# A change to a kernel

A Trainium2 kernel in raw Bass. Each change is traced through the code before it is run; then its result is given, and at the end why.

## The inputs

From the reference program:

~~~python
kernel_name = 'mk_xattn_ffn_d4_seqx_r8_cc7b8e'
~~~

The reference program's inputs, by name, type and shape:

~~~text
x: float32 [4, 256, 256]
ctx_2048: float32 [4, 256, 256]
mask_BxS2_ik0: int32 [4, 256]
mask_1xSxS2_ff0: float32 [1, 256, 256]
L0_xattn_Wq: float32 [256, 256]
L0_xattn_bq: float32 [256]
L0_xattn_Wk: float32 [256, 256]
L0_xattn_bk: float32 [256]
L0_xattn_Wv: float32 [256, 256]
L0_xattn_bv: float32 [256]
L0_xattn_Wo: float32 [256, 256]
L0_xattn_bo: float32 [256]
L0_xattn_ln_gamma: float32 [256]
L0_xattn_ln_beta: float32 [256]
L0_xattn_residual_scale: float32 []
L0_ffn_w_gate: float32 [256, 8]
L0_ffn_W1: float32 [8, 256, 128]
L0_ffn_b1: float32 [8, 128]
L0_ffn_W2: float32 [8, 128, 256]
L0_ffn_b2: float32 [8, 256]
L1_xattn_Wq: float32 [256, 2048]
L1_xattn_bq: float32 [2048]
L1_xattn_Wk: float32 [256, 512]
L1_xattn_bk: float32 [512]
L1_xattn_Wv: float32 [256, 512]
L1_xattn_bv: float32 [512]
L1_xattn_Wo: float32 [2048, 256]
L1_xattn_qn_w: float32 [128]
L1_xattn_kn_w: float32 [128]
L1_ffn_W_up: float32 [1024, 256]
L1_ffn_b_up: float32 [1024]
L1_ffn_W_down: float32 [128, 1024]
L1_ffn_b_down: float32 [128]
L1_ffn_W_q: float32 [1024, 128]
L1_ffn_keys: float32 [8, 45, 2, 64]
L1_ffn_down_embed: float32 [2048, 128]
L1_ffn_up_embed: float32 [2048, 256]
L2_xattn_Wi: float32 [768, 16]
L2_xattn_bi: float32 [16]
L2_xattn_Wf: float32 [768, 16]
L2_xattn_bf: float32 [16]
L2_xattn_ln_scale: float32 [256]
L2_ffn_gate_w: float32 [8, 256]
L2_ffn_gate_b: float32 [8]
L2_ffn_expert_bias: float32 [8]
L2_ffn_w_gate_up: float32 [8, 704, 256]
L2_ffn_w_down: float32 [8, 256, 352]
L3_ffn_gate_w: float32 [64, 256]
L3_ffn_gate_bias: float32 [64]
L3_ffn_w_up_shared: float32 [256, 512]
L3_ffn_w_down_shared: float32 [512, 256]
L3_ffn_w1_experts: float32 [64, 256, 128]
L3_ffn_w2_experts: float32 [64, 128, 256]
~~~

## The kernel

This version passes the check below. Parts that the changes do not touch are left out, as marked.

~~~python
from contextlib import ExitStack
import concourse.bass as bass
from concourse import mybir
ALU = mybir.AluOpType
ACT = mybir.ActivationFunctionType
# ... lines 6 to 11 stand in the diff
NT = B * S // P
KC = D // P
TOK = B * S
HALF = 512
A_NH, A_HD = 16, 16
M_E, M_I = 8, 128
G_NH, G_NKV, G_HD = 16, 4, 128
K_UP, K_NH, K_NK, K_TOP = 1024, 8, 45, 8
K_E = K_NK * K_NK
# ... lines 21 to 23 left out
R_E, R_G, R_I, R_SH = 64, 8, 128, 512
# ... lines 25 to 28 left out
WA_N, WB_N, SC_N = 10240, 17408, 12288
class Chain:
    def __init__(self, eng, sem):
        self.eng, self.sem, self.n = eng, sem, 0
    def done(self, ins):
        self.n += 1
        ins.then_inc(self.sem, 1)
        self.eng.wait_ge(self.sem, self.n)
# ... lines 37 to 39 left out
def network(nc, w, out):
    with ExitStack() as ctx:
        def sb(name, shape, dt=F32):
            return ctx.enter_context(nc.sbuf_tensor(f"{name}_sb", shape, dt))
        def sem(name):
            return ctx.enter_context(nc.semaphore(name))
        k = Kernel()
        k.nc, k.w, k.out = nc, w, out
        k.bank = [ctx.enter_context(nc.psum_tensor(f"bank{i}", [P, 512], F32)) for i in range(8)]
        k.x = sb("x", [P, NT, D])
        k.xn = sb("xn", [P, NT, D])
        k.xnT = sb("xnT", [P, KC, TOK])
        k.ctx = sb("ctx", [P, NT, D])
# ... lines 53 to 59 stand in the diff
        k.ln_stats = sb("ln_stats", [P, NT, 6])
        k.ln_mv = sb("ln_mv", [P, NT, 2])
        k.ln_var = sb("ln_var", [P, NT])
        k.ln_std = sb("ln_std", [P, NT])
        k.ln_rstd = sb("ln_rstd", [P, NT])
        k.dve_chain = Chain(nc.vector, sem("dve_own"))
        k.act_chain = Chain(nc.scalar, sem("act_own"))
        k.pool_chain = Chain(nc.gpsimd, sem("pool_own"))
        k.l4w = sb("small_weights", [P, 680])
# ... lines 69 to 75 stand in the diff
                k.sem = lambda name, c=local, nums=nums: c.enter_context(nc.semaphore(name, num=next(nums)))
                k.clear_other = lambda eng, n=n, other=other: eng.sem_clear(other) if n else None
                k.sb = lambda name, shape, dt=F32, c=local: c.enter_context(nc.sbuf_tensor(f"{name}_sb", shape, dt))
                step(k)
        k.sem = sem
        store(k)
        assert k.stop or k.loads == LOADS
class Kernel:
    stop = None
def area(t, at, *shape):
    n = 1
    for s in shape:
        n *= s
    v = t[:, at:at + n]
    if len(shape) == 2:
        return v.rearrange("p (a b) -> p a b", b=shape[1])
    if len(shape) == 3:
        return v.rearrange("p (a b c) -> p a b c", b=shape[1], c=shape[2])
    return v
def load(eng, k, dst, src, name):
    k.loads[name] = k.loads.get(name, 0) + 1
    eng.dma_start(dst, src).then_inc(k.weights_here[name], 16)
def wait_weights(eng, k, name):
# ... lines 99 to 108 stand in the diff
def ln_sems(k, tag):
    return {n: k.sem(f"{tag}_{n}") for n in ("ln_var_ready", "ln_std_ready", "xn_ready", "xT_full", "xnT_ready")}
def ln_dve(k, s):
    dve, nc = k.dve_chain, k.nc
    for t in range(NT):
        last = nc.vector.bn_stats(k.ln_stats[:, t, :], k.x[:, t, :])
    dve.done(last)
    for t in range(NT):
        last = nc.vector.bn_aggr(k.ln_mv[:, t, :], k.ln_stats[:, t, :])
    dve.done(last)
    nc.vector.tensor_scalar(k.ln_var[:], k.ln_mv[:, :, 1], 1e-5, None, ALU.add).then_inc(s["ln_var_ready"], 1)
    nc.vector.wait_ge(s["ln_std_ready"], 1)
    dve.done(nc.vector.reciprocal(k.ln_rstd[:], k.ln_std[:]))
    for t in range(NT):
        nc.vector.tensor_scalar(k.xn[:, t, :], k.x[:, t, :], k.ln_mv[:, t, 0:1], k.ln_rstd[:, t:t + 1],
                                ALU.subtract, ALU.mult).then_inc(s["xn_ready"], 1)
def ln_act(k, s, transposed=True):
    nc = k.nc
    nc.scalar.wait_ge(s["ln_var_ready"], 1)
    nc.scalar.activation(k.ln_std[:], k.ln_var[:], ACT.Sqrt).then_inc(s["ln_std_ready"], 1)
    if transposed:
        for t in range(NT):
            nc.scalar.wait_ge(s["xT_full"], t + 1)
            nc.scalar.activation(k.xnT[:, :, t * P:(t + 1) * P],
                                 k.bank[t % 2][:, 0:D].rearrange("p (a b) -> p a b", a=KC),
                                 ACT.Copy).then_inc(s["xnT_ready"], 1)
def ln_pe(k, s):
    nc = k.nc
    for t in range(NT):
        nc.tensor.wait_ge(s["xn_ready"], t + 1)
        wait_slot(nc.tensor, s["xnT_ready"], t, 2)
        for c in range(KC):
            last = nc.tensor.transpose(k.bank[t % 2][:, c * P:(c + 1) * P], k.xn[:, t, c * P:(c + 1) * P], k.ident[:])
        last.then_inc(s["xT_full"], 1)
    nc.tensor.wait_ge(s["xnT_ready"], NT)
def start(k):
    nc, w = k.nc, k.w
    x_here, ctx_here, ident_ready = k.sem("x_here"), k.sem("ctx_here"), k.sem("ident_ready")
    cT_full, cT_ready = k.sem("cT_full"), k.sem("cT_ready")
    with nc.Block() as block:
        @block.sync
        def _(sp):
            k.clear_other(sp)
            sp.dma_start(k.x[:], w["x"]).then_inc(x_here, 16)
            sp.dma_start(k.ctx[:], w["ctx"]).then_inc(ctx_here, 16)
            l0_loads(k, sp)
            sp.wait_ge(x_here, 16)
        @block.gpsimd
        def _(pool):
            pool_chain = k.pool_chain
            pool_chain.done(nc.gpsimd.memset(k.ident[:], 0.0))
            nc.gpsimd.affine_select(out=k.ident[:], in_=k.ident[:], compare_op=ALU.not_equal, fill=1.0,
                                    base=0, pattern=[[-1, P]], channel_multiplier=1).then_inc(ident_ready, 1)
        @block.vector
        def _(dve):
            dve.wait_ge(ident_ready, 1)
            g = k.ident[:].rearrange("p (a e c) -> p a e c", e=2, c=16)
            nc.vector.tensor_reduce(k.even[:], g[:, :, 0, :], AX.XY, ALU.add)
            nc.vector.tensor_reduce(k.odd[:], g[:, :, 1, :], AX.XY, ALU.add)
        @block.tensor
        def _(pe):
            pe.wait_ge(ident_ready, 1)
            pe.wait_ge(ctx_here, 16)
            for t in range(NT):
                wait_slot(pe, cT_ready, t, 4)
                for c in range(KC):
                    last = nc.tensor.transpose(k.bank[t % 4][:, c * P:(c + 1) * P], k.ctx[:, t, c * P:(c + 1) * P],
                                               k.ident[:])
                last.then_inc(cT_full, 1)
        @block.scalar
        def _(act):
            for t in range(NT):
                act.wait_ge(cT_full, t + 1)
                nc.scalar.activation(k.ctxT[:, :, t * P:(t + 1) * P],
                                     k.bank[t % 4][:, 0:D].rearrange("p (a b) -> p a b", a=KC),
                                     ACT.Copy).then_inc(cT_ready, 1)
def store(k):
    nc = k.nc
    out_stored = k.sem("out_stored")
    with nc.Block() as block:
        @block.sync
        def _(sp):
            for name, n in k.loads.items():
                sp.wait_ge(k.weights_here[name], 16 * n)
            sp.dma_start(k.out, k.x[:]).then_inc(out_stored, 16)
            sp.wait_ge(out_stored, 16)
def l0_views(k):
    v = {n: area(k.WA, i * 512, KC, D) for i, n in enumerate(("wq", "wk", "wv", "wo"))}
    at = 2048
    for n in ("bv", "bo", "gamma", "beta"):
        v[n] = area(k.WA, at, D)
        at += D
    v["bq"], v["bk"] = area(k.WA, at, KC), area(k.WA, at + KC, KC)
    v["rs"] = area(k.WA, at + 2 * KC, 1)
    v["mask"] = area(k.WA, at + 8, NT).bitcast(I32)
    return v
def l0_loads(k, eng):
    v, w = l0_views(k), k.w
    load(eng, k, k.WA[:, 0:2048], w["l0_w"], "l0")
# ... lines 208 to 213 left out
def l0(k):
    nc, bank = k.nc, k.bank
    v = l0_views(k)
    s = ln_sems(k, "l0")
    proj_full, kT_ready, qT_ready = k.sem("l0_proj_full"), k.sem("l0_kT_ready"), k.sem("l0_qT_ready")
    v_full, v_ready = k.sem("l0_v_full"), k.sem("l0_v_ready")
    scores_full, clip_done, exp_done, pv_done = (k.sem(f"l0_{n}") for n in ("scores_full", "clip_done", "exp_done", "pv_done"))
    sums_ready, turned_full, heads_ready, hT_full, hT_ready, o_full, o_used = (
        k.sem(f"l0_{n}") for n in ("sums_ready", "turned_full", "heads_ready", "hT_full", "hT_ready", "o_full", "o_used"))
    var_ready, std_ready = k.sem("l0_var_ready"), k.sem("l0_std_ready")
    qT = area(k.SC, 0, KC, TOK)
    kT = [area(k.SC, 2048 * (1 + e), KC, TOK) for e in range(2)]
    v1 = area(k.SC, 6144, NT, A_NH, 32)
    clipped = area(k.SC, 10240, 4, 512)
    sums = area(k.WB, 7424, 4, TOK)
    hTs = k.xnT
    probs = area(k.WB, 12288, 8, 512)
    heads = k.xn
    hi = k.sb("l0_hi", [P, NT])
    z = k.sb("l0_z", [P, 6, A_NH])
    bors = k.sb("l0_bors", [P, D])
    rsc = k.sb("l0_rsc", [P, 1])
    delta = area(k.SC, 0, NT, D)
    PAIRS = B * A_NH // 2
    with nc.Block() as block:
        @block.sync
        def _(sp):
            k.clear_other(sp)
            l1_loads(k, sp)
            l4_loads(k, sp)
        @block.tensor
        def _(pe):
            wait_weights(pe, k, "l0")
            def project(g, wt, src):
                c, n = divmod(g % 4, 2)
# ... lines 249 to 252 left out
                for kc in range(KC):
                    last = nc.tensor.matmul(bank[2 + g % 2][:], wt[:, kc, c * P:(c + 1) * P],
                                            src[:, kc, n * HALF:(n + 1) * HALF], start=(kc == 0), stop=(kc == KC - 1))
# ... lines 256 to 265 left out
            for g in range(4, 8):
                project(g, v["wq"], k.xnT)
# ... lines 268 to 282 left out
            def scores(i):
                b, hp = divmod(i, A_NH // 2)
# ... lines 285 to 293 left out
            def values(i):
                b, hp = divmod(i, A_NH // 2)
# ... lines 296 to 325 left out
        def _(dve):
            chain = k.dve_chain
            wait_weights(dve, k, "l0")
            chain.done(nc.vector.tensor_scalar(hi[:], v["mask"], 0.5, 400.0, ALU.is_gt, ALU.mult))
            chain.done(nc.vector.tensor_scalar(hi[:], hi[:], -200.0, None, ALU.add))
# ... lines 331 to 334 left out
            for g in range(4):
                c, n = divmod(g, 2)
                dve.wait_ge(proj_full, g + 1)
                nc.vector.tensor_scalar(kT[0][:, c, n * HALF:(n + 1) * HALF], bank[2 + g % 2][:], v["bk"][:, c:c + 1],
                                        k.even[:], ALU.add, ALU.mult)
                nc.vector.tensor_scalar(kT[1][:, c, n * HALF:(n + 1) * HALF], bank[2 + g % 2][:], v["bk"][:, c:c + 1],
# ... lines 341 to 346 left out
            def clip(u):
                i, tc = divmod(u, 2)
# ... lines 349 to 351 left out
                nc.vector.tensor_scalar(clipped[:, u % 4, :], bank[u % 4][:], -200.0, hi[:, 2 * b + tc:2 * b + tc + 1],
                                        ALU.max, ALU.min).then_inc(clip_done, 1)
            def normalize(t):
                dve.wait_ge(turned_full, t + 1)
                src = bank[4 + t % 2][:].rearrange("p (h d) -> p h d", d=32)
                zz = [z[:, j, :] for j in range(6)]
                chain.done(nc.vector.tensor_copy(zz[0], src[:, :, A_HD]))
# ... lines 359 to 363 left out
                nc.vector.tensor_tensor(heads[:, t, :].rearrange("p (h d) -> p h d", h=A_NH), src[:, :, 0:A_HD],
# ... lines 365 to 383 left out
            nc.vector.tensor_scalar(k.ln_var[:], k.ln_mv[:, :, 1], 1e-5, None, ALU.add).then_inc(var_ready, 1)
            dve.wait_ge(std_ready, 1)
            chain.done(nc.vector.reciprocal(k.ln_rstd[:], k.ln_std[:]))
            for t in range(NT):
                last = nc.vector.tensor_scalar(delta[:, t, :], delta[:, t, :], k.ln_mv[:, t, 0:1], k.ln_rstd[:, t:t + 1],
                                               ALU.subtract, ALU.mult)
# ... lines 390 to 394 left out
        def _(act):
            wait_weights(act, k, "l0")
            ln_act(k, s)
            for g in range(4):
                c, n = divmod(g, 2)
                act.wait_ge(proj_full, 5 + g)
                nc.scalar.activation(qT[:, c, n * HALF:(n + 1) * HALF], bank[2 + g % 2][:], ACT.Identity,
                                     bias=v["bq"][:, c:c + 1]).then_inc(qT_ready, 1)
            def keep_sums(n):
                b, half = divmod(n, 2)
                act.wait_ge(pv_done, 4 * (n + 1))
                nc.scalar.activation(sums[:, 2 * half:2 * half + 2, b * S:(b + 1) * S],
                                     bank[6 + half][:].rearrange("p (c n) -> p c n", n=S), ACT.Copy).then_inc(sums_ready, 1)
            for u in range(2 * PAIRS):
                act.wait_ge(clip_done, u + 1)
                if u >= 8:
                    act.wait_ge(pv_done, (u - 8) // 2 + 1)
                nc.scalar.activation(probs[:, u % 8, :], clipped[:, u % 4, :], ACT.Exp, scale=0.25).then_inc(exp_done, 1)
                if u % 8 == 3 and u > 8:
                    keep_sums(u // 8 - 1)
            keep_sums(2 * B - 1)
            for t in range(NT):
                act.wait_ge(hT_full, t + 1)
                nc.scalar.activation(hTs[:, :, t * P:(t + 1) * P],
                                     bank[t % 2][:, 0:D].rearrange("p (a b) -> p a b", a=KC), ACT.Copy).then_inc(hT_ready, 1)
            act.wait_ge(var_ready, 1)
            nc.scalar.activation(k.ln_std[:], k.ln_var[:], ACT.Sqrt).then_inc(std_ready, 1)
# ... lines 422 to 431 left out
def softmax_dve(k, lg, prob, mx, sm, rs, sub_ready, exp_ready):
# ... lines 433 to 435 left out
    nc.vector.tensor_tensor(lg, lg, mx.unsqueeze(2).to_broadcast(shape), ALU.subtract).then_inc(sub_ready, 1)
# ... lines 437 to 440 left out
def l1(k):
    nc, bank = k.nc, k.bank
    v = l1_views(k)
    s = ln_sems(k, "l1")
    (gate_full, sub_ready, exp_ready, sub2_ready, exp2_ready, comb_ready, combT_full, combT_ready,
     up_full, gelu_done, down_full, down_used) = (
        k.sem(f"l1_{n}") for n in ("gate_full", "sub_ready", "exp_ready", "sub2_ready", "exp2_ready", "comb_ready",
                                   "combT_full", "combT_ready", "up_full", "gelu_done", "down_full", "down_used"))
    hT = area(k.SC, 0, 2, TOK)
    at = 2048
# ... lines 451 to 454 left out
    with nc.Block() as block:
        @block.sync
        def _(sp):
            k.clear_other(sp)
            l2_loads(k, sp)
        @block.tensor
        def _(pe):
# ... lines 462 to 467 left out
            last.then_inc(gate_full, 1)
            def up(e):
                for n in range(2):
# ... lines 471 to 473 left out
                        last = nc.tensor.matmul(bank[3 + g % 2][:], v["w1"][:, e, c, :], k.xnT[:, c, n * HALF:(n + 1) * HALF],
                                                start=(c == 0), stop=(c == KC - 1))
                    last.then_inc(up_full, 1)
            def down(use, lhsT, rhs):
                for j in range(4):
                    u = use + j
                    wait_slot(pe, down_used, u, 4)
# ... lines 481 to 484 left out
                    last.then_inc(down_full, 1)
# ... lines 486 to 499 left out
        def _(dve):
            chain = k.dve_chain
            ln_dve(k, s)
            dve.wait_ge(gate_full, 1)
# ... lines 504 to 509 left out
            nc.vector.tensor_tensor(comb, prob, top[:, :, 0:1].to_broadcast(shape), ALU.subtract).then_inc(sub2_ready, 1)
# ... lines 511 to 517 left out
            for u in range(4 * (M_E + 1)):
                e, j = divmod(u, 4)
                dve.wait_ge(down_full, u + 1)
                if u >= 4:
                    dve.wait_ge(down_used, u - 3)
                src = bank[down_banks[u % 4]]
                if e == 0:
                    nc.vector.tensor_tensor(k.x[:, 2 * j:2 * j + 2, :], k.x[:, 2 * j:2 * j + 2, :],
                                            src[:].rearrange("p (a b) -> p a b", b=D), ALU.add).then_inc(down_used, 1)
# ... lines 527 to 531 left out
                last.then_inc(down_used, 1)
        @block.scalar
        def _(act):
            ln_act(k, s)
            wait_weights(act, k, "l1")
            act.wait_ge(sub_ready, 1)
            nc.scalar.activation(prob, lg, ACT.Exp).then_inc(exp_ready, 1)
            act.wait_ge(sub2_ready, 1)
            nc.scalar.activation(lg, comb, ACT.Exp).then_inc(exp2_ready, 1)
            act.wait_ge(combT_full, 1)
            for n in range(2):
                nc.scalar.activation(combT[0:M_E, n * HALF:(n + 1) * HALF], bank[(7, 2)[n]][0:M_E, :], ACT.Copy
                                     ).then_inc(combT_ready, 1)
            for g in range(2 * M_E):
                e, n = divmod(g, 2)
                act.wait_ge(up_full, g + 1)
                if e >= 2:
                    act.wait_ge(down_full, 4 * e)
                nc.scalar.activation(hT[:, e % 2, n * HALF:(n + 1) * HALF], bank[3 + g % 2][:], ACT.Gelu,
                                     bias=v["b1"][:, e:e + 1]).then_inc(gelu_done, 1)
def l2_views(k):
    at = 7424
# ... lines 554 to 568 left out
def l2(k):
    nc, bank = k.nc, k.bank
    v = l2_views(k)
    s = ln_sems(k, "l2")
    (kv_full, kb_ready, v_ready, ksq_ready, kstd_ready, kn_ready, kTt_full, kT_ready,
     q_full, q_used, qss_ready, qstd_ready, qr_ready, qT_full, qT_ready,
     s_full, s_used, max_ready, exp_done, norm_done, pT_full, pT_ready, pv_full, oT_ready, o_full, o_used) = (
        k.sem(f"l2_{n}") for n in (
# ... lines 577 to 590 left out
    sq = area(k.WB, 15360, 2048)
# ... lines 592 to 596 left out
    with nc.Block() as block:
        @block.sync
        def _(sp):
            k.clear_other(sp)
            l3_loads(k, sp)
# ... lines 602 to 690 left out
        def _(dve):
# ... lines 692 to 752 left out
            dve.wait_ge(s["xT_full"], NT)
# ... lines 754 to 769 left out
        def _(act):
            act.wait_ge(ksq_ready, 1)
            nc.scalar.activation(kstd[:], kss[:], ACT.Sqrt).then_inc(kstd_ready, 1)
# ... lines 773 to 777 left out
            def queries(t):
                for j in range(4):
# ... lines 780 to 782 left out
                    nc.scalar.activation(qT[t % 2][:, 4 * j:4 * j + 4, :], bank[2][:].rearrange("p (h d) -> p h d", d=P),
                                         ACT.Copy).then_inc(qT_ready, 1)
                act.wait_ge(qss_ready, t + 1)
                nc.scalar.activation(qstd[:, t, :], qss[:, t, :], ACT.Sqrt).then_inc(qstd_ready, 1)
# ... lines 787 to 793 left out
            def turned(g):
                for tc in range(2):
# ... lines 796 to 798 left out
                    nc.scalar.activation(pT[:, g % 2, tc, :], bank[(6, 3)[tc]][:], ACT.Copy).then_inc(pT_ready, 1)
            def values(g):
# ... lines 801 to 804 left out
                nc.scalar.activation(oT[:, 4 * kv:4 * kv + 4, :], bank[7][:].rearrange("p (h d) -> p h d", d=P),
                                     ACT.Copy).then_inc(oT_ready, 1)
# ... lines 807 to 828 left out
def l3(k):
    nc, bank = k.nc, k.bank
    v = l3_views(k)
    s = ln_sems(k, "l3")
    (up_full, up_ready, priv_full, priv_ready, g_full, g_ready, sim_full, sim_used,
     top_ready, z_ready, topexp_ready, zfull, zused, s_ready, e_ready, f_done, u_ready, silu_done, acc_done, accT_full, accT_ready, o_full,
     o_used) = (
        k.sem(f"l3_{n}") for n in (
# ... lines 837 to 862 left out
    with nc.Block() as block:
        @block.sync
        def _(sp):
            k.clear_other(sp)
            w = k.w
            load(sp, k, k.WB[:, 4864:6912], w["l3_down_e"], "l3_embeds")
            load(sp, k, k.WB[:, 6912:11008], w["l3_up_e"], "l3_embeds")
        @block.tensor
        def _(pe):
# ... lines 872 to 877 left out
            for g in range(2 * UC):
# ... lines 879 to 883 left out
                last.then_inc(up_full, 1)
# ... lines 885 to 933 left out
        def _(dve):
# ... lines 935 to 939 left out
            def choose(t):
# ... lines 941 to 954 left out
                nc.vector.tensor_tensor(bexp[:, t % 2, :, :], best[:], best[:, :, 0:1].to_broadcast([P, K_NH, K_TOP]),
                                        ALU.subtract).then_inc(top_ready, 1)
# ... lines 957 to 980 left out
        def _(pool):
            pool.wait_ge(sim_used, NT)
            for i in range(NU):
                t, h = divmod(i, K_NH)
                wait_slot(pool, acc_done, i, NS)
                nc.gpsimd.tensor_tensor(ut[i % NS].rearrange("p (a b) -> p a b", b=K_NK),
                                        sim[:, t, h, :].unsqueeze(2).to_broadcast([P, K_NK, K_NK]),
                                        sim[:, t, K_NH + h, :].unsqueeze(1).to_broadcast([P, K_NK, K_NK]),
                                        ALU.add).then_inc(s_ready, 1)
        @block.scalar
        def _(act):
            wait_weights(act, k, "l3")
            ln_act(k, s)
            for g in range(2 * UC):
                c, n = divmod(g, 2)
                act.wait_ge(up_full, g + 1)
# ... lines 997 to 1012 left out
            def z_scores(t):
                for j, (c0, cn) in enumerate(ZC):
# ... lines 1015 to 1018 left out
                    nc.scalar.activation(zt[t % 2][:, c0:c0 + cn], bank[4 + u % 2][:, 0:cn], ACT.Copy).then_inc(zused, 1)
# ... lines 1020 to 1029 left out
            def turned(t):
# ... lines 1031 to 1033 left out
                for j in range(4):
                    nc.scalar.activation(accT[:, 4 * j:4 * j + 4, :], bank[j][:].rearrange("p (c n) -> p c n", n=P),
                                         ACT.Copy).then_inc(accT_ready, 1)
# ... lines 1037 to 1062 left out
def l4(k):
    nc, bank = k.nc, k.bank
    v = l4_views(k)
    s = ln_sems(k, "l4")
    (g_full, g_ready, abs_ready, exp_ready, ln_ready, em_arg, em_ready, gT_full, gT_ready, sel_ready, kE_ready, mask_ready,
     mb_full, qk_full, t_ready, d_ready, c_ready, pv_full, sums_ready, turned_full, heads_ready, var_ready, std_ready) = (
        k.sem(f"l4_{n}") for n in (
# ... lines 1070 to 1077 left out
    aT, emT = area(k.SC, 8192, NT, A_NH), area(k.SC, 8320, NT, A_NH)
    at = 8448
# ... lines 1080 to 1086 left out
    sq = k.xnT
    hmu, hvar = (area(k.SC, i * NHT, NHT) for i in range(2))
    UN = B * A_NH
    with nc.Block() as block:
        @block.sync
        def _(sp):
            k.clear_other(sp)
            load(sp, k, k.ctx[:], k.w["ctx"], "ctx_again")
            l5_loads(k, sp)
        @block.gpsimd
        def _(pool):
            chain = k.pool_chain
            chain.done(nc.gpsimd.memset(sel, 0.0))
            nc.gpsimd.affine_select(out=sel, in_=sel, compare_op=ALU.not_equal, fill=1.0, base=0,
                                    pattern=[[-1, A_NH], [0, P]], channel_multiplier=1).then_inc(sel_ready, 1)
            chain.done(nc.gpsimd.memset(cap, 0.0))
            for c0 in (0, 2 * P):
                last = nc.gpsimd.affine_select(out=cap[:, c0:c0 + P], in_=cap[:, c0:c0 + P], compare_op=ALU.is_ge, fill=-BIG,
                                               base=0, pattern=[[1, P]], channel_multiplier=-1)
            last.then_inc(mask_ready, 1)
        @block.tensor
        def _(pe):
            wait_weights(pe, k, "l4")
            ln_pe(k, s)
            for i in range(2):
                for n in range(2):
                    for c in range(6):
                        src = k.xnT if c < KC else k.ctxT
# ... lines 1115 to 1126 left out
            def scores(u):
# ... lines 1128 to 1136 left out
                nc.tensor.matmul(bank[2 + u % 4][:, S:CW], key[:, (2 * b + 1) * P:(2 * b + 2) * P],
                                 k.xnT[base:base + 32, c, b * S + P:(b + 1) * S], start=True, stop=True).then_inc(qk_full, 1)
# ... lines 1139 to 1160 left out
        def _(dve):
# ... lines 1162 to 1170 left out
            nc.vector.tensor_copy(v1[:, :, :, 0:A_HD].rearrange("p t h d -> p (t h) d"),
                                  k.ctx[:].rearrange("p t (h d) -> p (t h) d", h=A_NH)).then_inc(kE_ready, 1)
# ... lines 1173 to 1181 left out
            for b in range(B):
                bs = slice(b * S, (b + 1) * S)
# ... lines 1184 to 1188 left out
            nc.vector.tensor_copy(aT, bank[6][:, 0:NHT].rearrange("p (t h) -> p t h", h=A_NH))
# ... lines 1190 to 1192 left out
            def exponent(u):
                b, h = divmod(u, A_NH)
# ... lines 1195 to 1197 left out
                nc.vector.scalar_tensor_tensor(tb[:, u % 4, 0:S], bank[u % 2][:, 0:S], aT[:, 2 * b, h:h + 1], cap[:, 0:S],
                                               ALU.add, ALU.min)
                nc.vector.scalar_tensor_tensor(tb[:, u % 4, S:CW], bank[u % 2][:, P:S], aT[:, 2 * b + 1, h:h + 1], cap[:, S:CW],
# ... lines 1201 to 1207 left out
            def normalize(t):
                dve.wait_ge(turned_full, t + 1)
                src = bank[2 + t % 4][:].rearrange("p (h d) -> p h d", d=32)
                n = [nrm[:, j, :] for j in range(4)]
                chain.done(nc.vector.tensor_copy(n[0], src[:, :, A_HD]))
# ... lines 1213 to 1216 left out
                nc.vector.tensor_tensor(heads[:, t, :].rearrange("p (h d) -> p h d", h=A_NH), src[:, :, 0:A_HD],
# ... lines 1218 to 1229 left out
            s3 = sq[:].rearrange("p a (g d) -> p (a g) d", d=A_HD)
# ... lines 1231 to 1233 left out
            chain.done(nc.vector.tensor_tensor(h3, h3, hmu.unsqueeze(2).to_broadcast(shape), ALU.subtract))
# ... lines 1235 to 1243 left out
        def _(act):
            ln_act(k, s)
            wait_weights(act, k, "l4")
            for i in range(2):
                for n in range(2):
                    act.wait_ge(g_full, 2 * i + n + 1)
                    nc.scalar.activation((ig, fg)[i][:, n * HALF:(n + 1) * HALF], bank[2 + 2 * i + n][0:A_NH, :], ACT.Identity,
                                         bias=(v["bi"], v["bf"])[i]).then_inc(g_ready, 1)
            act.wait_ge(abs_ready, 1)
            k.act_chain.done(nc.scalar.activation(nab, nab, ACT.Exp))
            nc.scalar.activation(nab, nab, ACT.Ln, bias=1.0).then_inc(ln_ready, 1)
            act.wait_ge(em_arg, 1)
            nc.scalar.activation(em, em, ACT.Exp, scale=-1.0).then_inc(em_ready, 1)
            def keep_sums(n):
                b, half = divmod(n, 2)
                act.wait_ge(pv_full, 8 * (n + 1))
                nc.scalar.activation(sums[:, 2 * half:2 * half + 2, b * S:(b + 1) * S],
                                     bank[6 + half][:].rearrange("p (c n) -> p c n", n=S), ACT.Copy).then_inc(sums_ready, 1)
            for u in range(UN):
                act.wait_ge(t_ready, u + 1)
                nc.scalar.activation(tb[:, u % 4, :], tb[:, u % 4, :], ACT.Exp).then_inc(d_ready, 1)
                if u % 8 == 5 and u > 8:
                    keep_sums(u // 8 - 1)
            keep_sums(2 * B - 1)
            act.wait_ge(var_ready, 1)
            nc.scalar.activation(hmu, hvar, ACT.Sqrt).then_inc(std_ready, 1)
def l5_views(k):
    return {"gu": area(k.WB, 0, E_E, KC, 2 * E_I), "dn": area(k.WB, 11264, E_E, 3, D),
            "gate": area(k.l4w, 450, KC, E_E), "gate_b": area(k.l4w, 466, E_E), "bias": area(k.l4w, 474, E_E)}
def l5_loads(k, eng):
# ... lines 1274 to 1277 left out
    load(eng, k, k.WB[:, 0:11264], w["l5_gu"], "l5")
    load(eng, k, k.WB[:, 11264:17408], w["l5_dn"], "l5")
def l5(k):
    nc, bank = k.nc, k.bank
    v = l5_views(k)
    s = ln_sems(k, "l5")
    (gate_full, sub_ready, exp_ready, comb_ready, up_full, silu_ready, inter_ready, down_full, down_used) = (
        k.sem(f"l5_{n}") for n in ("gate_full", "sub_ready", "exp_ready", "comb_ready", "up_full", "silu_ready",
                                   "inter_ready", "down_full", "down_used"))
    inter = [area(k.SC, 3072 * i, 3, TOK) for i in range(2)]
# ... lines 1288 to 1291 left out
    with nc.Block() as block:
        @block.sync
        def _(sp):
            k.clear_other(sp)
            l7_loads(k, sp)
        @block.tensor
        def _(pe):
            wait_weights(pe, k, "l5")
            ln_pe(k, s)
            for t in range(NT):
                for c in range(KC):
                    last = nc.tensor.matmul(bank[4][:, t * E_E:(t + 1) * E_E], k.xnT[:, c, t * P:(t + 1) * P],
                                            v["gate"][:, c, :], start=(c == 0), stop=(c == KC - 1))
            last.then_inc(gate_full, 1)
            def up(e):
                for n in range(2):
                    for ci, (c0, m) in enumerate(E_CH):
                        q = UPS * e + 3 * n + ci
                        wait_slot(pe, inter_ready, q, 2)
                        for i in range(2):
                            for c in range(KC):
                                last = nc.tensor.matmul(bank[2 * (q % 2) + i][0:m, :], v["gu"][:, e, c, i * E_I + c0:i * E_I + c0 + m],
                                                        k.xnT[:, c, n * HALF:(n + 1) * HALF], start=(c == 0), stop=(c == KC - 1))
                            last.then_inc(up_full, 1)
            def down(e):
                for j in range(4):
                    u = 4 * e + j
                    pe.wait_ge(inter_ready, UPS * e + 3 * (j // 2 + 1))
                    wait_slot(pe, down_used, u, 4)
# ... lines 1321 to 1325 left out
                    last.then_inc(down_full, 1)
# ... lines 1327 to 1333 left out
        def _(dve):
# ... lines 1335 to 1337 left out
            def intermediate(e):
                for n in range(2):
                    for ci, (c0, m) in enumerate(E_CH):
                        q = UPS * e + 3 * n + ci
                        dve.wait_ge(silu_ready, q + 1)
                        dve.wait_ge(up_full, 2 * q + 2)
                        if e >= 2:
                            dve.wait_ge(down_full, 4 * (e - 1))
                        nc.vector.tensor_tensor(inter[e % 2][0:m, ci, n * HALF:(n + 1) * HALF], sg[0:m, q % 2, :],
                                                bank[2 * (q % 2) + 1][0:m, :], ALU.mult).then_inc(inter_ready, 1)
            shape = [P, NT, E_E]
            dve.wait_ge(gate_full, 1)
# ... lines 1350 to 1360 left out
            for e in range(E_E):
                if e + 1 < E_E:
                    intermediate(e + 1)
                for j in range(4):
                    u = 4 * e + j
                    dve.wait_ge(down_full, u + 1)
                    if u >= 4:
                        dve.wait_ge(down_used, u - 3)
# ... lines 1369 to 1372 left out
                    last.then_inc(down_used, 1)
        @block.scalar
        def _(act):
            ln_act(k, s)
            act.wait_ge(sub_ready, 1)
            nc.scalar.activation(prob, lg, ACT.Exp).then_inc(exp_ready, 1)
            for q in range(UPS * E_E):
                m = E_CH[q % 3][1]
                act.wait_ge(up_full, 2 * q + 1)
                wait_slot(act, inter_ready, q, 2)
                nc.scalar.activation(sg[0:m, q % 2, :], bank[2 * (q % 2)][0:m, :], ACT.Silu).then_inc(silu_ready, 1)
def l6(k):
    nc, bank = k.nc, k.bank
    s = ln_sems(k, "l6")
    wq_ready, xq_ready, amT_full, dg_ready, bc_full, T_full, T_ready, o_full, o_used, identb_ready = (
        k.sem(f"l6_{n}") for n in ("wq_ready", "xq_ready", "amT_full", "dg_ready", "bc_full", "T_full", "T_ready",
# ... lines 1389 to 1394 left out
    xT = area(k.SC, 7168, 1024).bitcast(BF16).rearrange("p (c n) -> p c n", c=KC)
# ... lines 1396 to 1400 left out
    def quantize(chain, src, scale, dst, ready):
        chain.done(nc.vector.tensor_tensor(scaled.rearrange("p (b d) -> p b d", d=P), src,
# ... lines 1403 to 1406 left out
        nc.vector.tensor_tensor(dst, scaled, magic, ALU.subtract).then_inc(ready, 1)
        nc.vector.wait_ge(ready, 1)
    with nc.Block() as block:
        @block.sync
        def _(sp):
            k.clear_other(sp)
        @block.vector
        def _(dve):
# ... lines 1415 to 1417 left out
            chain.done(nc.vector.tensor_reduce(am, k.ctx[:].rearrange("p t (c d) -> p (t c) d", d=P), AX.X, ALU.max,
# ... lines 1419 to 1427 left out
            quantize(chain, k.ctx[:].rearrange("p t (c d) -> p (t c) d", d=P), rw, wq_b.rearrange("p t d -> p (t d)"), wq_ready)
# ... lines 1429 to 1452 left out
        def _(pe):
            pe.wait_ge(identb_ready, 1)
            nc.tensor.transpose(bank[2][0:NB, 0:P], am, k.ident[:]).then_inc(amT_full, 1)
            pe.wait_ge(dg_ready, 1)
            nc.tensor.matmul(bank[3][:, 0:NB], ones[0:NB, :], dg[0:NB, :], start=True, stop=True).then_inc(bc_full, 1)
            for i, (q, ready) in enumerate(((wq_b, wq_ready), (xq_b, xq_ready))):
                pe.wait_ge(ready, 1)
                for t in range(NT):
                    u = NT * i + t
                    wait_slot(pe, T_ready, u, 2)
                    for c in range(KC):
                        last = nc.tensor.transpose(bank[u % 2][:].bitcast(BF16)[:, c * P:(c + 1) * P], q[:, t, c * P:(c + 1) * P],
                                                   identb)
                    last.then_inc(T_full, 1)
            pe.wait_ge(T_ready, 2 * NT)
            for t in range(NT):
                wait_slot(pe, o_used, t, 2)
                b = t // 2
                for c in range(KC):
                    last = nc.tensor.matmul(bank[4 + t % 2][:, c * D:(c + 1) * D], xT[:, c, t * P:(t + 1) * P],
                                            wT[:, c, b * S:(b + 1) * S], start=True, stop=True)
                last.then_inc(o_full, 1)
        @block.scalar
        def _(act):
            for u in range(2 * NT):
                if u == NT:
                    ln_act(k, s, transposed=False)
                i, t = divmod(u, NT)
                act.wait_ge(T_full, u + 1)
                nc.scalar.activation((wT, xT)[i][:, :, t * P:(t + 1) * P],
                                     bank[u % 2][:].bitcast(BF16)[:, 0:D].rearrange("p (a b) -> p a b", a=KC),
                                     ACT.Copy).then_inc(T_ready, 1)
def l7_loads(k, eng):
    w = k.w
    load(eng, k, area(k.l4w, 482, KC, R_E), w["l7_gate"], "l7")
    load(eng, k, area(k.l4w, 610, R_E), w["l7_bias"].partition_broadcast(P), "l7")
    for i in range(R_RING):
        load_expert(eng, k, i)
def l7(k):
# ... lines 1492 to 1502 stand in the diff
    etop = area(k.SC, 6848, NT, 8)
    sm, rs = area(k.SC, 6912, NT), area(k.SC, 6920, NT)
    with nc.Block() as block:
        @block.sync
# ... lines 1507 to 1513 stand in the diff
            wait_weights(pe, k, "l7")
            ln_pe(k, s)
            for t in range(NT):
                for c in range(KC):
                    last = nc.tensor.matmul(bank[2][:, t * R_E:(t + 1) * R_E], k.xnT[:, c, t * P:(t + 1) * P],
# ... lines 1519 to 1544 stand in the diff
                    up(i + 1)
                down(i)
        @block.vector
# ... lines 1548 to 1553 stand in the diff
            sg = sb_.rearrange("p t (g e) -> p (t g) e", e=8)
            for j in range(NT * R_G):
                last = nc.vector.max(gtop[:, j, :], sg[:, j, :])
            chain.done(last)
            gsf = gs.rearrange("p t g -> p (t g)")
            chain.done(nc.vector.tensor_tensor(gsf, gtop[:, :, 0], gtop[:, :, 1], ALU.add))
            for t in range(NT):
                last = nc.vector.max(gtop8[:, t, :], gs[:, t, :])
            chain.done(last)
# ... lines 1563 to 1567 left out
            for t in range(NT):
                last = nc.vector.max(etop[:, t, :], masked[:, t, :])
            chain.done(last)
            chain.done(nc.vector.tensor_tensor(masked, masked, etop[:, :, 5:6].to_broadcast(shape), ALU.is_ge))
            chain.done(nc.vector.tensor_tensor(route, sc, masked, ALU.mult))
            chain.done(nc.vector.tensor_reduce(sm, route, AX.X, ALU.add))
            chain.done(nc.vector.tensor_scalar(sm, sm, 1e-20, None, ALU.add))
            chain.done(nc.vector.reciprocal(rs, sm))
            chain.done(nc.vector.tensor_scalar(rs, rs, 2.5, None, ALU.mult))
# ... lines 1577 to 1582 stand in the diff
                src = bank[4 + u % 4]
                if i < R_SHC:
                    last = nc.vector.tensor_tensor(k.x[:, 2 * j:2 * j + 2, :], k.x[:, 2 * j:2 * j + 2, :],
                                                   src[:].rearrange("p (a b) -> p a b", b=D), ALU.add)
                else:
                    for m in range(2):
                        t = 2 * j + m
                        last = nc.vector.scalar_tensor_tensor(k.x[:, t, :], src[:, m * D:(m + 1) * D],
                                                              route[:, t, i - R_SHC:i - R_SHC + 1], k.x[:, t, :],
                                                              ALU.mult, ALU.add)
# ... lines 1593 to 1610 stand in the diff
    import concourse.bacc as bacc
    from concourse.bass_utils import run_bass_kernel_spmd
    f = {n: np.asarray(a) for n, a in inputs.items()}
    def tiles(a):
        return np.ascontiguousarray(a.reshape(-1, P, a.shape[-1]).transpose(1, 0, 2))
    def column(a):
        return np.ascontiguousarray(a.reshape(-1, P).T)
    def row(a):
# ... lines 1619 to 1626 left out
    shared_up = f["L3_ffn_w_up_shared"].reshape(D, R_SHC, R_I).transpose(1, 0, 2)
    shared_dn = f["L3_ffn_w_down_shared"].reshape(R_SHC, R_I, D)
    ups = np.concatenate([shared_up, f["L3_ffn_w1_experts"]]).reshape(R_ITEMS, KC, P, R_I).transpose(0, 2, 1, 3)
    dns = np.concatenate([shared_dn, f["L3_ffn_w2_experts"]])
    arrays = {
        "x": tiles(f["x"].reshape(TOK, D)), "ctx": tiles(f["ctx_2048"].reshape(TOK, D)),
# ... lines 1633 to 1653 left out
        "experts3": np.concatenate([ups.reshape(R_ITEMS, P, KC * R_I), dns], 2),
# ... lines 1655 to 1667 left out
~~~

## The check

Each version is built for the chip and then run in the instruction-level simulator with its race detector on. The run must end, and the outputs must be finite and agree with the reference within bounds. A version can fail by a data race, a semaphore race, a deadlock, NaN or inf, wrong values, a read of memory that it has not written, or a refusal by the build. The simulator fills memory that was never written with NaN and refuses most reads of bytes that still belong to an earlier tile.

## Change 1, to the kernel above

~~~diff
--- before.py
+++ after.py
@@ -6,6 +6,7 @@
 AX = mybir.AxisListType
 F32 = mybir.dt.float32
 BF16 = mybir.dt.bfloat16
+F32R = mybir.dt.float32r
 I32 = mybir.dt.int32
 P = 128
 B, S, D = 4, 256, 256
@@ -53,7 +54,6 @@
         k.ctxT = sb("ctxT", [P, KC, TOK])
         k.ident = sb("ident", [P, P])
         k.WA = sb("WA", [P, WA_N])
-        k.WB = sb("WB", [P, WB_N])
         k.SC = sb("SC", [P, SC_N])
         k.even = sb("even", [P, 1])
         k.odd = sb("odd", [P, 1])
@@ -69,7 +69,11 @@
         k.weights_here = {name: sem(f"weights_{name}_here") for name in LOADS}
         k.loads = {}
         k.ring_here = [sem(f"expert_slot_here{i}") for i in range(R_RING)]
+        wb_area = ctx.enter_context(ExitStack())
+        k.WB = wb_area.enter_context(nc.sbuf_tensor("WB_sb", [P, WB_N], F32))
         for n, step in enumerate(STEPS[:k.stop or len(STEPS)]):
+            if step is l7:
+                wb_area.close()
             with ExitStack() as local:
                 mine, other = SEM_SETS[n % 2], SEM_SETS[(n + 1) % 2]
                 nums = iter(mine)
@@ -99,10 +103,10 @@
     eng.wait_ge(k.weights_here[name], 16 * LOADS[name])
 LOADS = {"l0": 9, "l1": 5, "l2": 9, "l3": 6, "l3_embeds": 2, "l4": 4, "ctx_again": 1, "l5": 5, "l7": 2}
 R_RING = 20
+R_SPLIT = 4
 R_ITEMS = R_SHC + R_E
-def expert_slot(k, i):
-    at = (i % R_RING) * 512
-    return area(k.WA, at, KC, R_I), area(k.WA, at + 256, D)
+def expert_raw(k, i):
+    return area(k.WA, (i % R_RING) * 512, 512)
 def load_expert(eng, k, i):
     at = (i % R_RING) * 512
     eng.dma_start(k.WA[:, at:at + 512], k.w["experts3"][i]).then_inc(k.ring_here[i % R_RING], 16)
@@ -1492,11 +1496,15 @@
     nc, bank = k.nc, k.bank
     gate, gbias = area(k.l4w, 482, KC, R_E), area(k.l4w, 610, R_E)
     s = ln_sems(k, "l7")
-    gate_full, sig_ready, route_ready, up_full, relu_used, act_ready, down_full, down_used = (
-        k.sem(f"l7_{n}") for n in ("gate_full", "sig_ready", "route_ready", "up_full", "relu_used", "act_ready",
-                                   "down_full", "down_used"))
-    aT = area(k.SC, 0, 2, TOK)
-    r = area(k.SC, 2048, 4, 512)
+    (gate_full, sig_ready, x_hi_ready, x_lo_ready, w_hi_ready, w_lo_ready, up_full, relu_used, a_hi_ready, a_lo_ready, down_full,
+     down_used) = (
+        k.sem(f"l7_{n}") for n in ("gate_full", "sig_ready", "x_hi_ready", "x_lo_ready", "w_hi_ready", "w_lo_ready", "up_full",
+                                   "relu_used", "a_hi_ready", "a_lo_ready", "down_full", "down_used"))
+    xT = [k.sb(f"l7_xT_{n}", [P, KC, TOK], F32R) for n in ("hi", "lo")]
+    wt = [k.sb(f"l7_w_{n}", [P, R_SPLIT, 512], F32R) for n in ("hi", "lo")]
+    aT = [k.sb(f"l7_a_{n}", [P, 2, TOK], F32R) for n in ("hi", "lo")]
+    r, sq = area(k.SC, 0, 4, 512), area(k.SC, 2048, 4, 512)
+    HI_LO = ((0, 0), (0, 1), (1, 0))
     sc, sb_, masked, route = (area(k.SC, 4096 + 512 * i, NT, R_E) for i in range(4))
     gtop = area(k.SC, 6144, NT * R_G, 8)
     gs, gtop8, gmask = (area(k.SC, 6656 + 64 * i, NT, R_G) for i in range(3))
@@ -1507,7 +1515,7 @@
         def _(sp):
             k.clear_other(sp)
             for i in range(R_RING, R_ITEMS):
-                sp.wait_ge(down_full, 4 * (i - R_RING + 1))
+                sp.wait_ge(w_lo_ready, i - R_RING + 1)
                 load_expert(sp, k, i)
         @block.tensor
         def _(pe):
@@ -1519,26 +1527,30 @@
                                             gate[:, c, :], start=(c == 0), stop=(c == KC - 1))
             last.then_inc(gate_full, 1)
             def up(i):
-                pe.wait_ge(k.ring_here[i % R_RING], 16 * (i // R_RING + 1))
-                w1, _ = expert_slot(k, i)
+                pe.wait_ge(w_hi_ready, i + 1)
+                pe.wait_ge(w_lo_ready, i + 1)
                 for n in range(2):
                     g = 2 * i + n
                     wait_slot(pe, relu_used, g, 2)
                     for c in range(KC):
-                        last = nc.tensor.matmul(bank[g % 2][:], w1[:, c, :], k.xnT[:, c, n * HALF:(n + 1) * HALF],
-                                                start=(c == 0), stop=(c == KC - 1))
+                        for a, b in HI_LO:
+                            last = nc.tensor.matmul(bank[g % 2][:], wt[a][:, i % R_SPLIT, c * R_I:(c + 1) * R_I],
+                                                    xT[b][:, c, n * HALF:(n + 1) * HALF],
+                                                    start=(c == 0 and a == b), stop=(c == KC - 1 and a == 1))
                     last.then_inc(up_full, 1)
             def down(i):
-                _, w2 = expert_slot(k, i)
                 for j in range(4):
                     u = 4 * i + j
-                    pe.wait_ge(act_ready, 2 * i + j // 2 + 1)
+                    if j % 2 == 0:
+                        pe.wait_ge(a_lo_ready, 2 * i + j // 2 + 1)
                     wait_slot(pe, down_used, u, 4)
                     for m in range(2):
                         t = 2 * j + m
-                        last = nc.tensor.matmul(bank[4 + u % 4][:, m * D:(m + 1) * D], aT[:, i % 2, t * P:(t + 1) * P], w2,
-                                                start=True, stop=True)
+                        for a, b in HI_LO:
+                            last = nc.tensor.matmul(bank[4 + u % 4][:, m * D:(m + 1) * D], aT[a][:, i % 2, t * P:(t + 1) * P],
+                                                    wt[b][:, i % R_SPLIT, D:2 * D], start=(a == b), stop=(a == 1))
                     last.then_inc(down_full, 1)
+            pe.wait_ge(x_lo_ready, NT)
             up(0)
             for i in range(R_ITEMS):
                 if i + 1 < R_ITEMS:
@@ -1548,6 +1560,18 @@
         def _(dve):
             chain = k.dve_chain
             ln_dve(k, s)
+            for t in range(NT):
+                ts = slice(t * P, (t + 1) * P)
+                dve.wait_ge(x_hi_ready, t + 1)
+                nc.vector.tensor_tensor(xT[1][:, :, ts], k.xnT[:, :, ts], xT[0][:, :, ts].bitcast(F32), ALU.subtract
+                                        ).then_inc(x_lo_ready, 1)
+            def weights_hi(i):
+                dve.wait_ge(k.ring_here[i % R_RING], 16 * (i // R_RING + 1))
+                if i >= R_SPLIT:
+                    dve.wait_ge(down_full, 4 * (i - R_SPLIT + 1))
+                nc.vector.tensor_copy(wt[0][:, i % R_SPLIT, :], expert_raw(k, i)).then_inc(w_hi_ready, 1)
+            for i in range(R_SPLIT - 1):
+                weights_hi(i)
             shape = [P, NT, R_E]
             dve.wait_ge(sig_ready, 1)
             chain.done(nc.vector.tensor_tensor(sb_, sc, gbias.unsqueeze(1).to_broadcast(shape), ALU.add))
@@ -1577,6 +1601,8 @@
             chain.done(nc.vector.tensor_tensor(route, route, rs.unsqueeze(2).to_broadcast(shape), ALU.mult))
             for u in range(4 * R_ITEMS):
                 i, j = divmod(u, 4)
+                if j == 1 and i + R_SPLIT - 1 < R_ITEMS:
+                    weights_hi(i + R_SPLIT - 1)
                 dve.wait_ge(down_full, u + 1)
                 if u >= 4:
                     dve.wait_ge(down_used, u - 3)
@@ -1593,18 +1619,43 @@
                 last.then_inc(down_used, 1)
         @block.scalar
         def _(act):
-            ln_act(k, s)
+            nc.scalar.wait_ge(s["ln_var_ready"], 1)
+            nc.scalar.activation(k.ln_std[:], k.ln_var[:], ACT.Sqrt).then_inc(s["ln_std_ready"], 1)
+            for t in range(NT):
+                act.wait_ge(s["xT_full"], t + 1)
+                src = bank[t % 2][:, 0:D].rearrange("p (a b) -> p a b", a=KC)
+                nc.scalar.activation(xT[0][:, :, t * P:(t + 1) * P], src, ACT.Copy).then_inc(x_hi_ready, 1)
+                nc.scalar.activation(k.xnT[:, :, t * P:(t + 1) * P], src, ACT.Copy).then_inc(s["xnT_ready"], 1)
             act.wait_ge(gate_full, 1)
             nc.scalar.activation(sc, bank[2][:, 0:NT * R_E].rearrange("p (t e) -> p t e", e=R_E), ACT.Sigmoid
                                  ).then_inc(sig_ready, 1)
             for g in range(2 * R_ITEMS):
                 i, n = divmod(g, 2)
                 act.wait_ge(up_full, g + 1)
+                if g >= 4:
+                    act.wait_ge(a_lo_ready, g - 3)
                 nc.scalar.activation(r[:, g % 4, :], bank[g % 2][:], ACT.Relu).then_inc(relu_used, 1)
                 act.wait_ge(relu_used, g + 1)
                 if i >= 2:
                     act.wait_ge(down_full, 4 * (i - 1))
-                nc.scalar.activation(aT[:, i % 2, n * HALF:(n + 1) * HALF], r[:, g % 4, :], ACT.Square).then_inc(act_ready, 1)
+                nc.scalar.activation(aT[0][:, i % 2, n * HALF:(n + 1) * HALF], r[:, g % 4, :], ACT.Square)
+                nc.scalar.activation(sq[:, g % 4, :], r[:, g % 4, :], ACT.Square).then_inc(a_hi_ready, 1)
+        @block.gpsimd
+        def _(pool):
+            def weights_lo(i):
+                pool.wait_ge(w_hi_ready, i + 1)
+                nc.gpsimd.tensor_tensor(wt[1][:, i % R_SPLIT, :], expert_raw(k, i), wt[0][:, i % R_SPLIT, :].bitcast(F32),
+                                        ALU.subtract).then_inc(w_lo_ready, 1)
+            for i in range(R_SPLIT - 1):
+                weights_lo(i)
+            for g in range(2 * R_ITEMS):
+                i, n = divmod(g, 2)
+                pool.wait_ge(a_hi_ready, g + 1)
+                ts = slice(n * HALF, (n + 1) * HALF)
+                nc.gpsimd.tensor_tensor(aT[1][:, i % 2, ts], sq[:, g % 4, :], aT[0][:, i % 2, ts].bitcast(F32), ALU.subtract
+                                        ).then_inc(a_lo_ready, 1)
+                if n == 0 and i + R_SPLIT - 1 < R_ITEMS:
+                    weights_lo(i + R_SPLIT - 1)
 STEPS = [start, l0, l1, l2, l3, l4, l5, l6, l7]
 def kernel(**inputs):
     import numpy as np
~~~

### Trace

1. The hunks in order.
- Names: adds `F32R`.
- Setup: `k.WB` leaves the fixed list and is entered last, in `wb_area`, which is closed when `step is l7`.
- Ring: `expert_slot` becomes `expert_raw`, a view of 512 columns in WA; `R_SPLIT = 4`.
- l7 names: twelve semaphores; new tensors `xT`, `wt`, `aT` as hi/lo pairs in F32R; `r` moves to SC 0..2047 and `sq` takes SC 2048..4095.
- SP: ring refill waits on `w_lo_ready` instead of `down_full`.
- PE: `up` and `down` issue three matmuls per product over `HI_LO`; banks 0-1 and 4-7.
- DVE: makes `xT[1]`, runs `weights_hi` before routing and at j == 1.
- ACT: `ln_act` is written out with two copies per tile; the squares go to `aT[0]` and `sq`.
- Pool: a new block makes `wt[1]` and `aT[1]`.

2. Space. Closing WB frees 17408 * 4 = 69632 bytes per partition. The new tensors take 2 * 2 * 1024 * 4 = 16384 (`xT`), 2 * 4 * 512 * 4 = 16384 (`wt`) and 2 * 2 * 1024 * 4 = 16384 (`aT`), in all 49152. WB is entered after the other permanent tensors, and step locals come and go above it, so nothing sits above it when it closes. l7 has no printed use of WB. This fits.

3. SC overlap. `r` ends at 2048, `sq` ends at 4096, and `sc` begins at 4096. No overlap.

4. Ring. Load i waits for `w_lo_ready >= i - 19`, so the subtraction for expert i-20 is finished. That subtraction waited `w_hi_ready` for i-20, so the DVE copy is finished too. For i = 20, the wait is 1 and expert 0 has been read by both. `weights_hi(20)` waits `ring_here[0] >= 32`, which only the second load can complete. PE no longer reads the ring. Closed.

5. Matmul flags. `up`: c=0 with (0,0) starts, c=0 with (0,1) and (1,0) accumulate, c=1 has no start, and stop falls on c=1 with (1,0). `down`: for each m, (0,0) starts and (1,0) stops. The second m's start clears the bits of the whole bank, but the first m's group is already complete and its data stays, as the Trainium skill's PSUM page states. The weight halves are columns 0:256 (two chunks of 128) and 256:512, the same layout that `expert_slot` had. Pool operands are all SBUF.

6. Does any slot of `wt` get overwritten early? `weights_hi(4)` waits `down_full >= 4`, so up(0) and down(0) are done on PE. `weights_lo(4)` waits `w_hi_ready >= 5`, which follows. The last call is for i = R_ITEMS - 1, made during expert R_ITEMS - 4. `R_ITEMS = R_SHC + R_E`; the bound check stops later calls in both DVE and Pool. Closed by `4 * (i - R_SPLIT + 1)`.

7. Is there a cycle? DVE calls `weights_hi(i+3)` after handling u = 4i, where `down_full >= 4i+1` already holds, so its wait for 4i returns. Pool calls `weights_lo(i+3)` after the low half of g = 2i; that needs DVE past u = 4i, which needs down(i) j=0, which needs `a_lo_ready >= 2i+1`, just produced. PE reaches down(i) after up(i+1), which needs `w_lo_ready >= i+2`, made by Pool at g = 2(i-2). up(i+1) also needs relu of g = 2i+1, whose `a_lo_ready >= 2i-2` wait concerns Pool's g = 2i-3. All of these lie earlier. At i = 0, `weights_lo(1)` comes from the first loop of three. No cycle.

8. Activation buffers. Relu g waits `a_lo_ready >= g - 3`, so Pool has finished g-4 and `sq` slot g%4 is free; its `r` was read before `a_hi_ready` rose. `aT[0]` slot i%2 waits `down_full >= 4*(i-1)`, which covers expert i-2. Pool waits for
`pool.wait_ge(a_hi_ready, g + 1)`
and reads both `sq` and `aT[0]`. The increment is on the second square, the later of the two; the Trainium skill's PSUM page gives ScalarE a strict FIFO queue, so the earlier square to `aT[0]` is behind it. Both inputs are covered.

9. The input split, same question: is the increment on the later write? ACT per tile:
`nc.scalar.activation(xT[0][:, :, t * P:(t + 1) * P], src, ACT.Copy).then_inc(x_hi_ready, 1)`
`nc.scalar.activation(k.xnT[:, :, t * P:(t + 1) * P], src, ACT.Copy).then_inc(s["xnT_ready"], 1)`
DVE:
`dve.wait_ge(x_hi_ready, t + 1)`
`nc.vector.tensor_tensor(xT[1][:, :, ts], k.xnT[:, :, ts], xT[0][:, :, ts].bitcast(F32), ALU.subtract`
Here the increment is on the first copy, and DVE reads the output of the second. For t = 0, `x_hi_ready` reaches 1 when `xT[0]` tile 0 is written; the copy to `k.xnT` tile 0 is then only queued or running.

10. Does some other wait order the read? DVE has run `ln_dve`, whose waits are on the chain and `ln_std_ready`; none follows `xnT_ready`. For t = 3, `x_hi_ready >= 4` implies `xnT` tiles 0 to 2 are done, by ACT queue order, but not tile 3. For t = 7, the same: tile 7 is not covered. PE waits `xnT_ready` in `ln_pe`, but DVE waits nothing from PE between. The suspicion stands for all eight tiles: a read of `k.xnT` on DVE against a write on ACT with nothing between them.

11. What would be met? `k.xnT` holds an earlier layer's numbers, so a stale read is finite, not NaN. Its wrong difference would be a large low part, but the detector sees the unordered pair at the read. Even if the timing let the values land, the pair remains unordered.

12. Remaining places. `src` in bank t%2 is released by `xnT_ready`, the later of ACT's two reads, so PE's `wait_slot` on two tiles is right. PE waits `x_lo_ready >= NT` before up(0), and `xnT_ready >= NT` before that, so banks 0 and 1 are free. Every operand of the F32R matmuls is written through an F32R view by ACT, DVE or Pool, so nothing printed points to a refusal; whether the builder accepts every such form is not settled by a skill page.

13. Ranking. The unordered `k.xnT` access of step 9 occurs on every schedule as an unordered pair, at the start of l7. No space, flag, ring or cycle fault was found before it. A refusal over F32R is the only rival and has no printed support. The forecast is a data race on `k.xnT` between ACT's second copy and DVE's subtraction.

Verdict before the run: it fails with a data race (chance of passing: 5 in 100).

### Result

The version failed with a data race.

~~~text
RaceCondition: Single-core race (core 0)
READ(xnT_sb) without proper synchronization with prior op WRITE(xnT_sb) which is Activation instruction #823, but this READ is only synchronized with Activation instructions through #822.
Prior Instruction I-15093 : ACT Activation out=[dt.float32@xnT_sb_set:[[2048, 128], [1024, 2], [1, 128]]] in=[dt.float32@bank0_set:[[512, 128], [1, 256]], 0, 1, 0] func=ActivationFunctionType.Copy  update:S[l7_xnT_ready]++1
Current Instruction I-13696 : DVE TensorTensor wait:S[l7_x_hi_ready]>=1 out=[dt.float32r@l7_xT_lo_sb_set:[[2048, 128], [1024, 2], [1, 128]]] in=[dt.float32@xnT_sb_set:[[2048, 128], [1024, 2], [1, 128]], dt.float32@l7_xT_hi_sb_set:[[2048, 128], [1024, 2], [1, 128]]] op=AluOpType.subtract  update:S[l7_x_lo_ready]++1
  Fi
~~~

## Trying a fix

Steps 9 and 10 found this fault. Activation #823 is the copy into `k.xnT` that raises `l7_xnT_ready`; the DVE subtraction, I-13696, waits only for `l7_x_hi_ready` >= 1, raised by the preceding copy, so it is covered only through #822.

~~~diff
--- before.py
+++ after.py
@@ -1564,4 +1564,5 @@
                 ts = slice(t * P, (t + 1) * P)
                 dve.wait_ge(x_hi_ready, t + 1)
+                dve.wait_ge(s["xnT_ready"], t + 1)
                 nc.vector.tensor_tensor(xT[1][:, :, ts], k.xnT[:, :, ts], xT[0][:, :, ts].bitcast(F32), ALU.subtract
                                         ).then_inc(x_lo_ready, 1)
~~~

Count t + 1 of `xnT_ready` is raised by the copy that writes tile t of `k.xnT`, so both subtraction inputs are complete for every t. ACT alone raises it, in order, without waiting for this DVE loop, so no cycle or semaphore race appears. The other pairs, with increments on the later square or on the Pool subtraction, trace as ordered. A fault hidden later in l7, or accuracy, is the remaining risk. Chance of passing: 88 in 100.

The patched version passed the check.

The run confirms that waiting for count t + 1 of `xnT_ready` orders the subtraction's read of tile t, and the check found no further fault; the patched version was not run on a chip. The patch cures the fault. It gives up only the overlap of each subtraction with its own tile's copy to `k.xnT`, which was the race itself. The kept wait on `x_hi_ready` covers `xT[0]` by its own increment.

## Why change 1 failed

The rule comes from the message and the code: a wait on a compute instruction's increment covers that instruction and the earlier compute ones on that engine, never a later one. Before the change no printed DVE line of l7 read `k.xnT`; PE did, behind `ln_pe`'s wait for all NT tiles.

A chip would likely be harmed too (not run): engines are unsynchronized by the Trainium skill's overview, so DVE can subtract from stale `k.xnT`.

The trace in hindsight. The forecast was right, by the true cause. Step 9 decided it by asking which copy carries the increment; step 10 showed that no other DVE wait covers `k.xnT`. Recounted from the code: 69632 and 49152 bytes, ring waits 1 and 32, `down_full` 4i, Pool's g = 2(i-2) and g = 2i-3. Steps 7 and 12 lean on `wait_slot`, whose body is left out. The patched version, with the same F32R matmuls, closes step 12's doubt about a build refusal, and the space, ring, split and activation orders of steps 2 to 8 raised nothing there. The trace named no second fault.

To carry over. When a producer makes two outputs in a row and a new consumer on another engine reads both, check that its waits cover both writes. For two compute writes it is enough that the awaited increment sits on the later write or on a still later compute instruction of that engine, or that the consumer also waits for the later write's own increment, as the patch does.
